# A change to a kernel

A Trainium2 kernel in Tile. Each change is traced through the code before it is run; then its result is given, and at the end why.

## The inputs

From the reference program:

~~~python
kernel_name = 'mk_sandwich_d2_jaxref_r4_773f9b'
~~~

The reference program's inputs, by name, type and shape:

~~~text
L0_attn_hidden_states: float32 [4, 512, 512]
L0_attn_in_proj_w: float32 [1024, 512]
L0_attn_gate_proj_w: float32 [1024, 512]
L0_attn_out_proj_w: float32 [512, 1024]
L0_attn_conv_weight: float32 [1024, 4]
L0_attn_conv_bias: float32 [1024]
L0_attn_dt_w: float32 [16, 64]
L0_attn_dt_b: float32 [16]
L0_attn_A_log: float32 [16, 64]
L0_attn_B: float32 [16, 64]
L0_attn_C: float32 [16, 64]
L0_attn_D: float32 [16, 64]
L0_ffn_gate_weight: float32 [8, 512]
L0_ffn_gate_up_weights: float32 [8, 704, 512]
L0_ffn_down_weights: float32 [8, 512, 352]
L0_ffn_shared_gate_up: float32 [1408, 512]
L0_ffn_shared_down: float32 [512, 704]
L1_attn_Wq: float32 [512, 2048]
L1_attn_Wk: float32 [512, 2048]
L1_attn_Wv: float32 [512, 2048]
L1_attn_Wa: float32 [512, 16]
L1_attn_ba: float32 [16]
L1_attn_Wb: float32 [512, 16]
L1_attn_bb: float32 [16]
L1_attn_Wg: float32 [512, 2048]
L1_attn_Wo: float32 [2048, 512]
L1_attn_qcw: float32 [2048, 4]
L1_attn_qcb: float32 [2048]
L1_attn_kcw: float32 [2048, 4]
L1_attn_kcb: float32 [2048]
L1_attn_vcw: float32 [2048, 4]
L1_attn_vcb: float32 [2048]
L1_attn_ln_w: float32 [128]
L1_attn_ln_b: float32 [128]
L1_ffn_switch_w: float32 [8, 262144]
L1_ffn_switch_b: float32 [8]
L1_ffn_w1: float32 [8, 32, 32]
L1_ffn_b1: float32 [8, 32]
L1_ffn_w2: float32 [8, 32, 32]
L1_ffn_b2: float32 [8, 32]
L1_ffn_w3: float32 [512, 512]
L1_ffn_b3: float32 [512]
~~~

## The kernel

This version passes the check below. Parts that the changes do not touch are left out, as marked.

~~~python
from contextlib import ExitStack
import numpy as np
import concourse.bass as bass
import concourse.tile as tile
from concourse import mybir
from concourse._compat import with_exitstack
F32 = mybir.dt.float32
I32 = mybir.dt.int32
U32 = mybir.dt.uint32
AF = mybir.ActivationFunctionType
ALU = mybir.AluOpType
AX = mybir.AxisListType
ENGINES = [getattr(mybir.EngineType, n) for n in ("PE", "DVE", "Activation", "Pool", "SP")]
P = 128
B, S, D = 4, 512, 512
NT = B * S // P
TPB = S // P
KD = D // P
EPS = 1e-5
CI, H1 = 1024, 16
NCT = CI // P
E, F, NX = 8, 352, 10
FCH = [(0, 128), (128, 128), (256, 96)]
NG = (2 * B * S + E * (P - 1)) // P
H2, CP = 16, P + 1
NPAIR = H2 // 2
BK, NCG = 32, 4
NM = BK // NCG
NB = P // BK
CHUNKS = [(c, j) for c in range(TPB) for j in range(2)]
UNITS = 2 * TPB
E2, HD = 8, 32
def _constants():
    i = np.arange(P)
    eye = np.eye(P)
    parts = {"ident": eye, "center": eye - 1.0 / P}
    row, col = i[:, None], i[None, :]
    parts["unit"] = np.stack(
        [i[:, None] // BK + NCG * np.arange(NM) == n for n in range(BK)], axis=2
    ).reshape(P, -1)
    dpad = np.zeros((P, TPB, CP))
    dpad[i, :, i + 1] = 1.0
    parts["dpad"] = dpad.reshape(P, -1)
    parts["half"] = i[:, None] // HD % 2 == np.arange(2)
    parts["ones"] = np.ones((P, P))
    parts["key"] = np.broadcast_to(E - np.arange(E), (P, E))
    pad1 = np.zeros((P, TPB, CP))
    pad1[:, :, 0] = 1.0
    parts["pad1"] = pad1.reshape(P, -1)
    at, n = {}, 0
# ... lines 51 to 63 stand in the diff
        self.users, self.tile = [], None
    def __call__(self):
        if self.tile is None:
            self.tile = self.make()
        return self.tile
class Op:
    def __init__(self, engine, us, due, trace, after, slots, landing):
        self.engine, self.us, self.due, self.trace = engine, us, due, trace
# ... lines 72 to 78 stand in the diff
    def slot(self, pool, tag, shape, bufs, free=False):
        late = pool is self.late
        def make():
            return (pool[0] if late else pool).tile(list(shape), F32, tag=tag, name=tag, bufs=bufs)
        slot = Slot(make, tag, late)
        queue = self.tags.setdefault(tag, {"bufs": bufs, "order": [], "live": [], "free": free})
        queue["order"].append(slot)
        return slot
    def op(self, engine, us, due, trace, after=(), slots=(), landing=0.0):
        after = [o for o in after if o]
        if any(slot.late for slot in slots):
            after.append(self.opening)
        op = Op(engine, us, due, trace, after, list(slots), landing)
        for slot in op.slots:
            slot.users.append(op)
        self.ops.append(op)
        return op
    def start(self, op, clock):
        at = max(clock, op.ready)
        taken = {}
        for slot in op.slots:
# ... lines 100 to 121 left out
        first = 0
# ... lines 123 to 162 left out
    def trace(self):
        nc, last = self.tc.nc, {}
        for ins in nc.cur_bb.bb.instructions:
            last[ins.engine] = ins.name
        for op in self.sequence():
            known = len(nc.cur_bb.bb.instructions)
            for slot in op.slots:
                slot()
            op.trace()
            for ins in nc.cur_bb.bb.instructions[known:]:
                if ins.engine not in ENGINES:
                    continue
                if ins.engine in last:
                    self.tc.add_manual_dep(
                        ins,
                        last[ins.engine],
                        mybir.DependencyInfo(
                            mybir.DependencyClass.NoSync, mybir.DependencyReason.DATA
                        ),
                        reason="planned order",
                    )
                last[ins.engine] = ins.name
@with_exitstack
def network(ctx: ExitStack, tc: tile.TileContext, a: dict, out: bass.AP):
    nc = tc.nc
    glob = ctx.enter_context(tc.tile_pool(name="glob", bufs=1))
    small = ctx.enter_context(tc.tile_pool(name="small", bufs=4))
    psum = ctx.enter_context(tc.tile_pool(name="psum", bufs=1, space=bass.MemoryType.PSUM))
    dram = ctx.enter_context(tc.tile_pool(name="dram", bufs=2, space=bass.MemoryType.DRAM))
    def ps(tag, shape=(P, 512)):
        return psum.tile(list(shape), F32, tag=tag, name=tag, bufs={"mm": 3, "tr": 3, "sq": 2}[tag])
    x_in = a["x"].rearrange("(i p) d -> i p d", p=P)
    early = ctx.enter_context(ExitStack())
    xp = early.enter_context(tc.tile_pool(name="xp", bufs=1))
    x = [xp.tile([P, D], F32, tag=f"x{i}", name=f"x{i}") for i in range(NT)]
    for i in range(TPB):
# ... lines 199 to 206 stand in the diff
    ident, ones = c("ident"), c("ones")
    xg = dram.tile([NG * P, D], F32, tag="xg", name="xg", bufs=1)
    yg = dram.tile([NG * P, D], F32, tag="yg", name="yg", bufs=1)
    xs = [dram.tile([P, D], F32, tag=f"xs{i}", name=f"xs{i}", bufs=1) for i in range(NT)]
    ys = [dram.tile([P, D], F32, tag=f"ys{i}", name=f"ys{i}", bufs=1) for i in range(NT)]
    mhalf = glob.tile([P, 1], F32, tag="mhalf", name="mhalf")
# ... lines 213 to 215 left out
        mv = small.tile([P, n, 2], F32, tag=f"mv{tag}", name="mv")
        for j, src in enumerate(srcs):
            st = small.tile([P, 6], F32, tag="st", name="st")
            nc.vector.bn_stats(st, src)
            nc.vector.bn_aggr(mv[:, j, :], st)
        rs = small.tile([P, n], F32, tag=f"rs{tag}", name="rs")
# ... lines 222 to 229 left out
        tp = ps("tr")
# ... lines 231 to 233 left out
    def norm_transposed(pool, dst, b):
        tiles = [x[b * TPB + i] for i in range(TPB)]
        mv, rs = stats(tiles, EPS, "x")
        for i in range(TPB):
            xn = pool.tile([P, D], F32, tag="xn", name="xn", bufs=2)
            normalise(xn, tiles[i], mv, rs, i)
            transposed(dst, xn, i)
        return mv, rs
    def residual(pool, i, y):
        mv, rs = stats([y], EPS, "r")
        yn = pool.tile([P, D], F32, tag="xn", name="yn", bufs=2)
        normalise(yn, y, mv, rs, 0)
        nc.gpsimd.tensor_tensor(x[i], x[i], yn, ALU.add)
    def project(dst, w, xT, n=KD):
        for k in range(n):
            nc.tensor.matmul(dst, lhsT=w(k), rhs=xT[:, k, :], start=k == 0, stop=k == n - 1)
    def conv_silu(pool, dst, p, w, bias):
        cv = pool.tile([P, S], F32, tag="cv", name="cv", bufs=2)
        nc.scalar.activation(cv, p, AF.Identity, bias=bias, scale=w[:, 3:4])
        for j in range(1, 4):
            nc.vector.scalar_tensor_tensor(
                cv[:, j:], p[:, : S - j], w[:, 3 - j : 4 - j], cv[:, j:], ALU.mult, ALU.add
            )
        sg = pool.tile([P, S], F32, tag="sg", name="sg", bufs=2)
        nc.scalar.activation(sg, cv, AF.Sigmoid)
        nc.gpsimd.tensor_tensor(dst, cv, sg, ALU.mult)
    def top2(pool, logits, g):
        def t(tag, shape):
            return pool.tile(shape, F32, tag=tag, name=tag, bufs=1)
# ... lines 263 to 270 left out
        ri = t("t2r", [P, g])
        nc.vector.tensor_reduce(ri, e, AX.X, ALU.add)
        nc.vector.reciprocal(ri, ri)
        hots, cur = [], e
        for k in range(2):
# ... lines 276 to 282 left out
            hot = t(f"t2h{k}", [P, g, E])
            nc.vector.tensor_tensor(hot, kk, bc(km), ALU.is_equal)
            hots.append(hot)
            if k == 0:
                cur = t("t2c", [P, g, E])
# ... lines 288 to 298 stand in the diff
            for w, name in ((w_in, "w_in"), (w_gate, "w_gate")):
                src = a[name].rearrange("(k p) c -> p k c", p=P)
                for k in range(KD):
                    nc.scalar.dma_start(w[:, k, :], src[:, k, :])
            src = a["w_out"].rearrange("(k p) d -> p k d", p=P)
            for k in range(0, NCT, 2):
# ... lines 305 to 393 stand in the diff
        with (
            tc.tile_pool(name="w2", bufs=2) as wp,
            tc.tile_pool(name="s2", bufs=1) as sp,
            tc.tile_pool(name="e2", bufs=2) as ep,
# ... lines 398 to 425 left out
                        pg, pu = ps("mm"), ps("mm")
# ... lines 427 to 433 left out
                    pd = ps("tr")
# ... lines 435 to 449 left out
                xT = home.tile([P, KD, S], F32, tag="xT", name="xT")
                norms.append(norm_transposed(sp, xT, b))
                lg = ps("sq")[:, : TPB * E]
# ... lines 453 to 474 left out
            def t(tag, shape, dtype=F32):
                return sp.tile(shape, dtype, tag=tag, name=tag)
# ... lines 477 to 481 left out
            inside = ps("sq")[:, : NT * E]
            nc.tensor.matmul(inside, lhsT=before, rhs=flat, start=True, stop=True)
            totals = ps("sq")[:, : NT * E]
# ... lines 485 to 503 left out
            tiles = t("tiles", [P, E])
# ... lines 505 to 533 left out
                gate = glob.tile([P, NT], F32, tag=f"gate{k}", name="gate")
# ... lines 535 to 550 left out
                xn = sp.tile([P, D], F32, tag="xn", name="row", bufs=2)
# ... lines 552 to 571 left out
                p = ps("tr")
# ... lines 573 to 576 left out
                pg, pu = ps("mm")[:, :F], ps("mm")[:, :F]
# ... lines 578 to 588 left out
                p = ps("tr")
# ... lines 590 to 597 left out
                pd = ps("sq")
# ... lines 599 to 614 left out
    def upper_layer(first):
        with (
            tc.tile_pool(name="b3", bufs=1, reuse_waits="tile") as bp,
            tc.tile_pool(name="p3", bufs=1, reuse_waits="tile") as pl,
        ):
# ... lines 620 to 650 left out
            def slot(tag, shape, bufs):
                return plan.slot(pl, tag, shape, bufs)
# ... lines 653 to 658 left out
            def bank(tag):
                return plan.slot(psum, tag, (P, 512), {"mm": 3, "tr": 3, "sq": 2}[tag], free=True)
# ... lines 661 to 664 left out
            def mm(dst, lhsT, rhs, start=True, stop=True):
                nc.tensor.matmul(dst, lhsT=lhsT, rhs=rhs, start=start, stop=stop)
            def rstd(rs, v, eps):
                nc.gpsimd.tensor_scalar(rs, v, eps, None, ALU.add)
                nc.gpsimd.tensor_tensor(rs, rs, mhalf.to_broadcast(list(rs.shape)), ALU.pow)
            def row_stats(src, where, due, after, us=0.7):
                mv, rs = (plan.slot(pl, n, [P, w], 6, free=True) for n, w in (("mv", 2), ("rs", 1)))
                def aggregate():
                    st = small.tile([P, 6], F32, tag="st", name="st")
# ... lines 674 to 680 stand in the diff
                return op(
                    "DVE",
                    us,
                    due,
                    lambda: nc.vector.tensor_scalar(
                        dst(), src(), mv()[:, 0:1], rs(), ALU.subtract, ALU.mult
                    ),
                    [r, *after],
                    [mv, rs, *where],
                )
            def columns(dst, src, i, due, after):
                tp = bank("tr")
                def turn():
                    for k in range(KD):
                        nc.tensor.transpose(one(tp(), k), one(src(), k), ident)
# ... lines 696 to 707 left out
            def shared_last(due):
# ... lines 709 to 712 left out
                def product(p, w, k, rhs, due, after, slots, stop):
                    return op("PE", 0.88, due, lambda: mm(p(), w(), rhs(), k == 0, stop), after, slots)
# ... lines 715 to 777 left out
                def renew():
                    first["close"]()
                    plan.late.append(
                        ctx.enter_context(
                            tc.tile_pool(name="l3", bufs=1, side="right", reuse_waits="tile")
# ... lines 783 to 785 left out
            def begin(b, due):
                xT = plan.slot(pl, "xT3", [P, KD, S], 3, free=True)
                turned, stored[b] = [], []
                for i in range(TPB):
# ... lines 790 to 820 left out
                    ad = op(
# ... lines 822 to 824 left out
                        lambda xr=xr, yr=yr: nc.gpsimd.tensor_tensor(xr(), xr(), yr(), ALU.add),
# ... lines 826 to 904 left out
                def keep():
                    nc.sync.dma_start(dd()[0], al().rearrange("h c t -> h (c t)"))
                    nc.sync.dma_start(dd()[1], ga())
                kept = op("SP", 0.2, due, keep, [sc], [al, ga, dd], landing=3.0)
                return {"xT": xT, "turned": turned, "dd": dd, "kept": kept, "nb": nb, "scaled": scaled}
# ... lines 910 to 916 stand in the diff
                for k in range(KD):
                    ops.append(
                        op(
                            "PE",
# ... lines 921 to 930 left out
            def prepare(seq, h, blocks, due):
# ... lines 932 to 954 left out
                    [m, seq["nb"]],
                )
# ... lines 957 to 963 stand in the diff
                        (1, qk, lambda: qk()[:, 0, :]),
                        (0, qk, lambda: qk()[:, 1, :]),
                        (2, vT, lambda: vT()),
                    )
                ):
                    d = due + 0.1 * n
                    w, cv, sg = slot("wh", [P, KD * P], 5), slot("cv", [P, S], 2), slot("sg", [P, S], 2)
# ... lines 971 to 974 left out
                    last = op(
# ... lines 976 to 982 left out
                        [p, cv],
                    )
# ... lines 985 to 991 stand in the diff
                                p()[:, : S - t],
                                cw[:, j, h, 3 - t : 4 - t],
                                cv()[:, t:],
# ... lines 995 to 1020 left out
                for half in range(2):
# ... lines 1022 to 1052 left out
                    masked.append(op("DVE", 0.7, due + 0.2, mask, [*pe, sc], [p, lp, m]))
                def give():
                    for n in range(NB):
                        at = q[n]
# ... lines 1057 to 1063 stand in the diff
                hd["kq"] = []
                for j in range(2):
                    hd["kq"].append(
# ... lines 1067 to 1089 left out
                def turn():
                    for cc in range(TPB - 1):
                        nc.tensor.transpose(one(tp(), cc), one(qk()[:, 0, :], cc), ident)
# ... lines 1093 to 1108 left out
            def solve(pair, heads, blocks, yi, free, due):
                lb, xb = slot("lb", [P, BK, BK], 1), slot("xb", [P, NM, BK], 1)
                def take():
                    flat = blocks().rearrange("j c n i t -> (j c n) (i t)")
                    for g in range(NCG):
                        nc.sync.dma_start(
# ... lines 1115 to 1121 stand in the diff
                    0.45,
                    due,
                    lambda: nc.gpsimd.tensor_copy(
                        xb(), c("unit").rearrange("p (m t) -> p m t", m=NM)
# ... lines 1126 to 1129 left out
                for i in range(BK - 1):
# ... lines 1131 to 1145 left out
                    d = due + 0.4 * i / BK
                    last = op("DVE", us, d, multiply, [last, ld], [lb, xb, term])
                    last = op("DVE", us, d, add, [last], [xb, term])
                solved = kept_slot("solved", [BK, NM, NCG, BK])
# ... lines 1150 to 1161 stand in the diff
                    return lps[u // TPB]()[at, u % TPB, 0, cols]
                def view(p, w):
                    return p()[:, : UNITS * w].rearrange("p (u c) -> p u c", c=w)
                turned = []
# ... lines 1166 to 1179 left out
                copies = {0: ("DVE", nc.vector.tensor_copy), 2: ("ACT", nc.scalar.copy)}
# ... lines 1181 to 1200 left out
                ps = {0: bank("tr"), 2: bank("tr")}
                def other(ps=ps):
                    for u in range(UNITS):
                        for n, p in ps.items():
# ... lines 1205 to 1211 stand in the diff
                        due + 0.05,
                        lambda n=n: yi[q[n], :, q[n + 1]],
                        lambda n=n, p=p: view(p, BK)[q[n]],
# ... lines 1215 to 1246 left out
            def recur(heads, yi, inverse, due):
# ... lines 1248 to 1250 left out
                for cc in range(TPB):
# ... lines 1252 to 1258 left out
                    for j, hd in enumerate(heads):
                        vT, lp, kq, gc, kt = hd["tiles"]
                        def error(j=j, p=p, vT=vT, kq=kq, st=st, cc=cc):
                            mm(half(p, j), one(vT(), cc), c("center"), True, not st)
                            if st:
                                mm(half(p, j), kq()[:, 0, cc - 1, :], st()[:, j, :], False, True)
# ... lines 1265 to 1271 stand in the diff
                                [p, r, vT, kq, *([st] if st else [])],
                            )
                        )
# ... lines 1275 to 1301 left out
                                mm(half(p, j), hd["tiles"][4]()[:, cc, :], u()[:, j, :])
# ... lines 1303 to 1308 left out
                            [p, u, st, *(hd["tiles"][4] for hd in heads)],
# ... lines 1310 to 1318 left out
                                        hd["tiles"][3]()[:, cc : cc + 1],
# ... lines 1320 to 1329 left out
                            [p, st, *([old] if old else []), *(hd["tiles"][3] for hd in heads)],
# ... lines 1331 to 1334 left out
                        vT, lp, kq, gc, kt = hd["tiles"]
# ... lines 1336 to 1357 left out
                    for j in range(2):
                        squares = lateslot("squares", [P, P], 1)
                        at = 2 * cc + j
# ... lines 1361 to 1367 stand in the diff
                                    o[cc]()[:, j, :],
                                    AF.Square,
                                    accum_out=ss()[:, at : at + 1],
# ... lines 1371 to 1375 left out
                return o, ss, outs, used
            def finish(seq, pair, o, ss, outs, y, due):
                rs = lateslot("rso", [P, UNITS], 2)
# ... lines 1379 to 1385 stand in the diff
                    h = 2 * pair + j
                    wg, wo = lateslot("wg", [P, KD * P], 2), lateslot("wo", [P, D], 2)
# ... lines 1388 to 1407 left out
                for j in range(2):
# ... lines 1409 to 1426 left out
                    def turn(p=p, j=j):
                        for cc in range(TPB):
                            nc.tensor.transpose(one(p(), cc), o[cc]()[:, j, :], ident)
# ... lines 1430 to 1441 left out
                    gated.append(
                        (
                            oT,
                            op(
# ... lines 1446 to 1448 left out
                                lambda oT=oT, gt=gt: nc.gpsimd.tensor_tensor(
# ... lines 1450 to 1496 left out
            def route(b, y, sums, due):
# ... lines 1498 to 1562 left out
                def t(tag, shape):
                    return lateslot(tag, shape, 1)
# ... lines 1565 to 1579 left out
                def choose():
# ... lines 1581 to 1584 left out
                    for k in range(2):
# ... lines 1586 to 1590 left out
                        if k == 0:
# ... lines 1592 to 1594 left out
                            now = cur()
                    nc.vector.tensor_tensor(
                        tmp(), hot(), ex().unsqueeze(1).to_broadcast([P, 2, E2]), ALU.mult
# ... lines 1598 to 1604 stand in the diff
                        pick(),
                        w12[:, 0].unsqueeze(1).to_broadcast([P, 2, HD, E2]),
                        hot().unsqueeze(2).to_broadcast([P, 2, HD, E2]),
# ... lines 1608 to 1660 left out
            def experts_of(b, r, due):
# ... lines 1662 to 1722 left out
                for i in range(TPB):
# ... lines 1724 to 1748 left out
                    ad = op(
# ... lines 1750 to 1752 left out
                        lambda xf=xf, yn=yn: nc.gpsimd.tensor_tensor(xf(), xf(), yn(), ALU.add),
# ... lines 1754 to 1790 left out
            plan.trace()
    state_space()
    upper_layer(experts())
def _by_channel(v, n):
# ... lines 1795 to 1801 stand in the diff
    dtw = t["L0_attn_dt_w"].reshape(CI)
# ... lines 1803 to 1810 stand in the diff
    for j in range(2):
        gu[j, :, :F] = shared[:, j * F : (j + 1) * F]
# ... lines 1813 to 1830 left out
    k2[:, P + E * NT : P + E * NT + NT] = np.arange(NT) * P
    k2[:, P + E * NT + NT :] = np.arange(NG)
    w12 = np.stack([t["L1_ffn_w1"].transpose(2, 1, 0), t["L1_ffn_w2"].transpose(2, 1, 0)], axis=1)
    b12 = np.stack([t["L1_ffn_b1"].T, t["L1_ffn_b2"].T], axis=1)
# ... lines 1835 to 1841 stand in the diff
        "w_out": t["L0_attn_out_proj_w"].T,
        "wr": _by_channel(t["L0_ffn_gate_weight"].T, KD),
# ... lines 1844 to 1872 left out
~~~

## The check

Each version is built for the chip and then run in the instruction-level simulator with its race detector on. The run must end, and the outputs must be finite and agree with the reference within bounds. A version can fail by a data race, a semaphore race, a deadlock, NaN or inf, wrong values, a read of memory that it has not written, or a refusal by the build. The simulator fills memory that was never written with NaN and refuses most reads of bytes that still belong to an earlier tile. Tile gives a tile its slot at its first write; tiles of one tag take their slots in the order in which the code first writes them, while other ready work may be reordered; a deadlock over slots is found when the kernel is built.

## Change 1, to the kernel above

~~~diff
--- before.py
+++ after.py
@@ -51,13 +51,9 @@
     for name, a in parts.items():
         at[name] = (n, n + a.shape[1])
         n += a.shape[1]
-    sel = np.zeros((H1, NCT, P))
-    for ct in range(NCT):
-        for half in range(2):
-            sel[2 * ct + half, ct, half * 64 : (half + 1) * 64] = 1.0
     packed = np.concatenate([np.asarray(a, np.float32) for a in parts.values()], axis=1)
-    return packed, at, sel.reshape(H1, -1).astype(np.float32)
-CONST, AT, SEL = _constants()
+    return packed, at
+CONST, AT = _constants()
 class Slot:
     def __init__(self, make, tag, late):
         self.make, self.tag, self.late = make, tag, late
@@ -72,7 +68,7 @@
         self.after, self.slots, self.landing = after, slots, landing
         self.then, self.missing, self.ready = [], 0, 0.0
 class Plan:
-    CROSS, DRAIN, AHEAD = 0.2, 0.2, 2.5
+    CROSS, DRAIN, AHEAD = 0.1, 0.2, 2.5
     def __init__(self, tc):
         self.tc, self.ops, self.tags = tc, [], {}
         self.late, self.opening = [], None
@@ -199,8 +195,6 @@
         nc.sync.dma_start(x[i], x_in[i])
     const = glob.tile([P, CONST.shape[1]], F32, tag="const", name="const")
     nc.scalar.dma_start(const, a["const"])
-    for i in range(TPB, NT):
-        nc.sync.dma_start(x[i], x_in[i])
     def c(name):
         lo, hi = AT[name]
         return const[:, lo:hi]
@@ -288,11 +282,9 @@
                 nc.vector.scalar_tensor_tensor(cur, hot, -2.0, e, ALU.mult, ALU.add)
         return e, ri, hots
     def state_space():
-        with tc.tile_pool(name="w1", bufs=1) as wp, tc.tile_pool(name="s1", bufs=2) as sp:
+        with tc.tile_pool(name="w1", bufs=1) as wp, tc.tile_pool(name="s1", bufs=1) as sp:
             prm = wp.tile([P, a["p1"].shape[1]], F32, tag="prm", name="prm")
             nc.scalar.dma_start(prm, a["p1"])
-            sel = wp.tile([H1, NCT * P], F32, tag="sel", name="sel")
-            nc.scalar.dma_start(sel, a["sel"])
             w_in = wp.tile([P, KD, CI], F32, tag="w_in", name="w_in")
             w_gate = wp.tile([P, KD, CI], F32, tag="w_gate", name="w_gate")
             w_out = wp.tile([P, NCT, D], F32, tag="w_out", name="w_out")
@@ -305,89 +297,340 @@
                 nc.scalar.dma_start(w_out[:, k : k + 2, :], src[:, k : k + 2, :])
             cw = prm[:, 0:32].rearrange("p (c k) -> p c k", k=4)
             cb, al, Bc, Cc, Dc = (prm[:, 32 + 8 * j : 40 + 8 * j] for j in range(5))
-            dtw = prm[:, 72:200].rearrange("p (c h) -> p c h", h=H1)
-            dtb = prm[:H1, 200:201]
+            dtw = prm[:, 72 : 72 + NCT * BK].rearrange("p (c h) -> p c h", h=BK)
+            dtb = prm[:, 72 + NCT * BK : 74 + NCT * BK]
             A = wp.tile([P, NCT], F32, tag="A", name="A")
             nc.scalar.activation(A, al, AF.Exp)
             nc.vector.tensor_scalar(A, A, -1.0, None, ALU.mult)
+            BC = wp.tile([P, NCT], F32, tag="BC", name="BC")
+            nc.vector.tensor_tensor(BC, Bc, Cc, ALU.mult)
             zero = wp.tile([P, D], F32, tag="zero", name="zero")
             nc.gpsimd.memset(zero, 0.0)
-            tiles = xg.rearrange("(j p) d -> p j d", p=P)
-            for j in range(0, NG, 13):
-                nc.sync.dma_start(
-                    tiles[:, j : j + 13, :], zero.unsqueeze(1).to_broadcast([P, 13, D])
-                )
+            plan = Plan(tc)
+            op = plan.op
+            HALF, LAST, OUT = 0.4, 0.2, 1.0
+            def slot(tag, shape, bufs):
+                return plan.slot(sp, tag, shape, bufs)
+            def bank(tag):
+                return plan.slot(psum, tag, (P, 512), {"mm": 3, "tr": 3, "sq": 2}[tag], free=True)
+            there = op("LD", 6.0, -9.0, lambda: None)
+            in_there = op("LD", 9.0, -9.0, lambda: None, [there])
+            gate_there = op("LD", 9.0, -9.0, lambda: None, [in_there])
+            out_there = op("LD", 9.0, -9.0, lambda: None, [gate_there])
+            def row_stats(src, where, due, after):
+                mv, rs = (plan.slot(sp, n, [P, w], 6, free=True) for n, w in (("mv", 2), ("rs", 1)))
+                def aggregate():
+                    st = small.tile([P, 6], F32, tag="st", name="st")
+                    nc.vector.bn_stats(st, src())
+                    nc.vector.bn_aggr(mv(), st)
+                def rstd():
+                    nc.gpsimd.tensor_scalar(rs(), mv()[:, 1:2], EPS, None, ALU.add)
+                    nc.gpsimd.tensor_tensor(rs(), rs(), mhalf, ALU.pow)
+                v = op("DVE", 0.9, due, aggregate, after, [mv, *where])
+                return mv, rs, op("POOL", 0.95, due, rstd, [v], [mv, rs])
+            def normalised(dst, src, st, where, due, us):
+                mv, rs, ready = st
+                return op(
+                    "DVE",
+                    us,
+                    due,
+                    lambda: nc.vector.tensor_scalar(
+                        dst(), src(), mv()[:, 0:1], rs(), ALU.subtract, ALU.mult
+                    ),
+                    [ready],
+                    [mv, rs, *where],
+                )
+            def product(p, lhsT, rhs, first, last, due, after, slots, us=0.88):
+                return op(
+                    "PE",
+                    us,
+                    due,
+                    lambda: nc.tensor.matmul(p(), lhsT=lhsT(), rhs=rhs(), start=first, stop=last),
+                    after,
+                    slots,
+                )
+            def clear(j, due):
+                tiles = xg.rearrange("(j p) d -> p j d", p=P)
+                op(
+                    "SP",
+                    0.42,
+                    due,
+                    lambda: nc.sync.dma_start(
+                        tiles[:, j : j + 3, :], zero.unsqueeze(1).to_broadcast([P, 3, D])
+                    ),
+                )
+            def decay_steps(half, X, made, d):
+                cts = sorted(X)
+                zp, zs = bank("sq"), slot("zs", [P, S], 1)
+                def steps():
+                    for j, ct in enumerate(cts):
+                        nc.tensor.matmul(
+                            zp()[j * BK : (j + 1) * BK, :],
+                            lhsT=dtw[:, ct, :],
+                            rhs=X[ct](),
+                            start=True,
+                            stop=True,
+                        )
+                last = op("PE", 2.3, d, steps, list(made.values()), [zp, zs, *X.values()])
+                last = op("ACT", 0.6, d, lambda: nc.scalar.copy(zs(), zp()), [last], [zp, zs])
+                zd, dd = (plan.slot(dram, n, [2 * NB, S], 2) for n in ("zd", "dtd"))
+                def store():
+                    for j in range(NB):
+                        nc.sync.dma_start(zd()[j * 2 : j * 2 + 2, :], zs()[j * BK : j * BK + 2, :])
+                last = op("SP", 1.7, d, store, [last], [zs, zd], landing=1.5)
+                z, w, s, q, r = (slot(n, [P, BK], 1) for n in ("sz", "sw", "ss", "sq", "sr"))
+                last = op(
+                    "SP",
+                    0.42,
+                    d,
+                    lambda: nc.sync.dma_start(z(), zd().rearrange("h (c t) -> (h c) t", t=BK)),
+                    [last],
+                    [zd, z],
+                    landing=2.5,
+                )
+                def before():
+                    nc.vector.tensor_scalar(z(), z(), dtb[:, half : half + 1], None, ALU.add)
+                    nc.vector.tensor_scalar(w(), z(), -1.0, None, ALU.mult)
+                    nc.vector.tensor_tensor(w(), w(), z(), ALU.min)
+                last = op("DVE", 0.4, d, before, [last], [z, w])
+                last = op(
+                    "ACT", 2.8, d, lambda: nc.scalar.activation(w(), w(), AF.Exp), [last], [w]
+                )
+                def softplus():
+                    nc.vector.tensor_scalar(s(), w(), 2.0, None, ALU.add)
+                    nc.vector.reciprocal(s(), s())
+                    nc.vector.tensor_tensor(s(), s(), w(), ALU.mult)
+                    nc.vector.tensor_tensor(q(), s(), s(), ALU.mult)
+                    nc.vector.tensor_scalar(r(), q(), 1.0 / 17.0, None, ALU.mult)
+                    for n in (15, 13, 11, 9, 7, 5, 3):
+                        nc.vector.scalar_tensor_tensor(r(), r(), 1.0 / n, q(), ALU.add, ALU.mult)
+                    nc.vector.scalar_tensor_tensor(r(), r(), 1.0, s(), ALU.add, ALU.mult)
+                    nc.vector.tensor_scalar(z(), z(), 0.0, 0.5, ALU.max, ALU.mult)
+                    nc.vector.tensor_tensor(r(), r(), z(), ALU.add)
+                    nc.vector.tensor_scalar(r(), r(), 2.0, None, ALU.mult)
+                last = op("DVE", 2.5, d, softplus, [last], [z, w, s, q, r])
+                kept = op(
+                    "SP",
+                    0.42,
+                    d,
+                    lambda: nc.sync.dma_start(dd().rearrange("h (c t) -> (h c) t", t=BK), r()),
+                    [last],
+                    [r, dd],
+                    landing=1.5,
+                )
+                return kept, dd
+            def sequence(b, due):
+                xT = slot("xT", [P, KD, S], 2)
+                turned = []
+                for i in range(TPB):
+                    xi = x[b * TPB + i]
+                    ld = there
+                    if b:
+                        ld = op(
+                            "SP",
+                            0.42,
+                            due - 0.8,
+                            lambda xi=xi, i=i: nc.sync.dma_start(xi, x_in[b * TPB + i]),
+                            landing=3.5,
+                        )
+                    d = due - 0.3 + 0.02 * i
+                    xn = slot("xn", [P, D], 2)
+                    st = row_stats(lambda xi=xi: xi, [xn], d, [ld])
+                    no = normalised(xn, lambda xi=xi: xi, st, [xn], d, 0.55)
+                    tp = bank("tr")
+                    def turn(tp=tp, xn=xn):
+                        for k in range(KD):
+                            nc.tensor.transpose(
+                                tp()[:, k * P : (k + 1) * P], xn()[:, k * P : (k + 1) * P], ident
+                            )
+                    t = op("PE", 0.6, d, turn, [no], [tp, xn, xT])
+                    turned.append(
+                        op(
+                            "ACT",
+                            0.6,
+                            d,
+                            lambda tp=tp, i=i: nc.scalar.copy(
+                                xT()[:, :, i * P : (i + 1) * P],
+                                tp().rearrange("p (k t) -> p k t", k=KD),
+                            ),
+                            [t],
+                            [tp, xT],
+                        )
+                    )
+                def projection(w, ready, ct, d, into):
+                    p, last = bank("mm"), None
+                    for k in range(KD):
+                        last = product(
+                            p,
+                            lambda k=k: w[:, k, ct * P : (ct + 1) * P],
+                            lambda k=k: xT()[:, k, :],
+                            k == 0,
+                            k == KD - 1,
+                            d,
+                            [*turned, ready, last],
+                            [p, xT, *into],
+                        )
+                    return p, last
+                G, gated = [], []
+                for half in range(2):
+                    cts = range(half * NB, half * NB + NB)
+                    at = due + (LAST if b == B - 1 else HALF) * half
+                    X, made = {}, {}
+                    for ct in cts:
+                        d = at + 0.03 * (ct % NB)
+                        cv, sg = slot("cv", [P, S], 2), slot("sg", [P, S], 2)
+                        xc = slot("X", [P, S], 9)
+                        p, last = projection(w_in, in_there, ct, d, [cv, sg, xc])
+                        last = op(
+                            "ACT",
+                            0.78,
+                            d,
+                            lambda p=p, cv=cv, ct=ct: nc.scalar.activation(
+                                cv(), p(), AF.Identity, bias=cb[:, ct : ct + 1], scale=cw[:, ct, 3:4]
+                            ),
+                            [last],
+                            [p, cv],
+                        )
+                        for t in range(1, 4):
+                            last = op(
+                                "DVE",
+                                0.75,
+                                d,
+                                lambda p=p, cv=cv, ct=ct, t=t: nc.vector.scalar_tensor_tensor(
+                                    cv()[:, t:],
+                                    p()[:, : S - t],
+                                    cw[:, ct, 3 - t : 4 - t],
+                                    cv()[:, t:],
+                                    ALU.mult,
+                                    ALU.add,
+                                ),
+                                [last],
+                                [p, cv],
+                            )
+                        last = op(
+                            "ACT",
+                            0.63,
+                            d,
+                            lambda cv=cv, sg=sg: nc.scalar.activation(sg(), cv(), AF.Sigmoid),
+                            [last],
+                            [cv, sg],
+                        )
+                        X[ct] = xc
+                        made[ct] = op(
+                            "POOL",
+                            1.3,
+                            d,
+                            lambda cv=cv, sg=sg, xc=xc: nc.gpsimd.tensor_tensor(
+                                xc(), cv(), sg(), ALU.mult
+                            ),
+                            [last],
+                            [cv, sg, xc],
+                        )
+                    kept, dd = decay_steps(half, X, made, at + 0.15)
+                    gates = {}
+                    for ct in cts:
+                        d = at + 0.15 + 0.03 * (ct % NB)
+                        g = slot("G", [P, S], 16)
+                        p, last = projection(w_gate, gate_there, ct, d, [g])
+                        G.append(g)
+                        gates[ct] = op(
+                            "ACT",
+                            0.6,
+                            d,
+                            lambda p=p, g=g: nc.scalar.activation(g(), p(), AF.Sigmoid),
+                            [last],
+                            [p, g],
+                        )
+                    dps, das = ([slot(n, [P, S], m) for _ in cts] for n, m in (("dp", 5), ("da", 6)))
+                    d = at + 0.3
+                    loads = []
+                    for ct, dp in zip(cts, dps):
+                        def spread(ct=ct, dp=dp):
+                            h = 2 * (ct % NB)
+                            nc.sync.dma_start(
+                                dp(), dd()[h : h + 2].unsqueeze(1).to_broadcast([2, P // 2, S])
+                            )
+                        loads.append(op("SP", 0.42, d, spread, [kept], [dd, dp], landing=3.0))
+                    def decays(cts=cts, dps=dps, das=das):
+                        for ct, dp, da in zip(cts, dps, das):
+                            nc.scalar.activation(da(), dp(), AF.Exp, scale=A[:, ct : ct + 1])
+                    ready = op("ACT", 5.1, d, decays, loads, [*dps, *das])
+                    for n, ct in enumerate(cts):
+                        xc, g, dp, da = X[ct], G[ct], dps[n], das[n]
+                        d = at + 0.3 + 0.05 * n
+                        st = slot("state", [P, S], 2)
+                        last = op(
+                            "DVE",
+                            0.7,
+                            d,
+                            lambda dp=dp, xc=xc, ct=ct: nc.vector.scalar_tensor_tensor(
+                                dp(), dp(), BC[:, ct : ct + 1], xc(), ALU.mult, ALU.mult
+                            ),
+                            [ready, made[ct]],
+                            [dp, xc],
+                        )
+                        last = op(
+                            "DVE",
+                            1.3,
+                            d,
+                            lambda dp=dp, da=da, st=st: nc.vector.tensor_tensor_scan(
+                                st(), da(), dp(), 0.0, ALU.mult, ALU.add
+                            ),
+                            [last],
+                            [dp, da, st],
+                        )
+                        last = op(
+                            "DVE",
+                            0.7,
+                            d,
+                            lambda st=st, xc=xc, ct=ct: nc.vector.scalar_tensor_tensor(
+                                st(), xc(), Dc[:, ct : ct + 1], st(), ALU.mult, ALU.add
+                            ),
+                            [last],
+                            [st, xc],
+                        )
+                        gated.append(
+                            op(
+                                "POOL",
+                                1.3,
+                                d,
+                                lambda g=g, st=st: nc.gpsimd.tensor_tensor(
+                                    g(), st(), g(), ALU.mult
+                                ),
+                                [last, gates[ct]],
+                                [g, st],
+                            )
+                        )
+                for i in range(TPB):
+                    n, d = b * TPB + i, due + OUT + 0.08 * i + (0.3 if b == B - 2 else 0.0)
+                    po, last, yn = bank("sq"), None, slot("yn", [P, D], 2)
+                    for ct in range(NCT):
+                        last = product(
+                            po,
+                            lambda ct=ct, i=i: G[ct]()[:, i * P : (i + 1) * P],
+                            lambda ct=ct: w_out[:, ct, :],
+                            ct == 0,
+                            ct == NCT - 1,
+                            d,
+                            [*gated, out_there, last],
+                            [po, G[ct], yn],
+                        )
+                    st = row_stats(po, [po, yn], d, [last])
+                    no = normalised(yn, po, st, [po, yn], d, 0.82)
+                    ad = op(
+                        "POOL",
+                        1.3,
+                        d,
+                        lambda n=n, yn=yn: nc.gpsimd.tensor_tensor(x[n], x[n], yn(), ALU.add),
+                        [no],
+                        [yn],
+                    )
+                    op("SP", 0.42, d, lambda n=n: nc.sync.dma_start(xs[n], x[n]), [ad], landing=3.0)
             for b in range(B):
-                xT = sp.tile([P, KD, S], F32, tag="xT", name="xT")
-                norm_transposed(sp, xT, b)
-                X = []
-                for ct in range(NCT):
-                    p = ps("mm")
-                    project(p, lambda k: w_in[:, k, ct * P : (ct + 1) * P], xT)
-                    xc = sp.tile([P, S], F32, tag="X", name="X", bufs=12)
-                    conv_silu(sp, xc, p, cw[:, ct, :], cb[:, ct : ct + 1])
-                    X.append(xc)
-                zp = ps("sq")[:H1, :]
-                for ct in range(NCT):
-                    nc.tensor.matmul(
-                        zp, lhsT=dtw[:, ct, :], rhs=X[ct], start=ct == 0, stop=ct == NCT - 1
-                    )
-                dt = softplus(sp, zp, dtb)
-                G = []
-                for ct in range(NCT):
-                    p = ps("mm")
-                    project(p, lambda k: w_gate[:, k, ct * P : (ct + 1) * P], xT)
-                    g = sp.tile([P, S], F32, tag="G", name="G", bufs=10)
-                    nc.scalar.activation(g, p, AF.Sigmoid)
-                    G.append(g)
-                for ct in range(NCT):
-                    one = slice(ct, ct + 1)
-                    dp = ps("tr")
-                    nc.tensor.matmul(
-                        dp, lhsT=sel[:, ct * P : (ct + 1) * P], rhs=dt, start=True, stop=True
-                    )
-                    da = sp.tile([P, S], F32, tag="da", name="da")
-                    nc.scalar.activation(da, dp, AF.Exp, scale=A[:, one])
-                    u = sp.tile([P, S], F32, tag="u", name="u")
-                    nc.vector.scalar_tensor_tensor(u, dp, Bc[:, one], X[ct], ALU.mult, ALU.mult)
-                    st = sp.tile([P, S], F32, tag="state", name="state")
-                    nc.vector.tensor_tensor_scan(st, da, u, 0.0, ALU.mult, ALU.add)
-                    dx = sp.tile([P, S], F32, tag="dx", name="dx")
-                    nc.scalar.activation(dx, X[ct], AF.Identity, scale=Dc[:, one])
-                    nc.vector.scalar_tensor_tensor(dx, st, Cc[:, one], dx, ALU.mult, ALU.add)
-                    nc.gpsimd.tensor_tensor(G[ct], dx, G[ct], ALU.mult)
-                for i in range(TPB):
-                    po = ps("sq")
-                    for ct in range(NCT):
-                        nc.tensor.matmul(
-                            po,
-                            lhsT=G[ct][:, i * P : (i + 1) * P],
-                            rhs=w_out[:, ct, :],
-                            start=ct == 0,
-                            stop=ct == NCT - 1,
-                        )
-                    residual(sp, b * TPB + i, po)
-                    nc.sync.dma_start(xs[b * TPB + i], x[b * TPB + i])
-    def softplus(pool, zp, bias):
-        def t(tag):
-            return pool.tile([H1, S], F32, tag=tag, name=tag, bufs=1)
-        z, w, s, q, r = t("sz"), t("sw"), t("ss"), t("sq_"), t("sr")
-        nc.vector.tensor_scalar(z, zp, bias, None, ALU.add)
-        nc.scalar.activation(w, zp, AF.Abs, bias=bias)
-        nc.scalar.activation(w, w, AF.Exp, scale=-1.0)
-        nc.vector.tensor_scalar(s, w, 2.0, None, ALU.add)
-        nc.vector.reciprocal(s, s)
-        nc.vector.tensor_tensor(s, s, w, ALU.mult)
-        nc.vector.tensor_tensor(q, s, s, ALU.mult)
-        nc.vector.tensor_scalar(r, q, 1.0 / 17.0, None, ALU.mult)
-        for n in (15, 13, 11, 9, 7, 5, 3):
-            nc.vector.scalar_tensor_tensor(r, r, 1.0 / n, q, ALU.add, ALU.mult)
-        nc.vector.scalar_tensor_tensor(r, r, 1.0, s, ALU.add, ALU.mult)
-        nc.vector.tensor_scalar(z, z, 0.0, 0.5, ALU.max, ALU.mult)
-        nc.vector.tensor_tensor(r, r, z, ALU.add)
-        dt = pool.tile([H1, S], F32, tag="dt", name="dt", bufs=2)
-        nc.vector.tensor_scalar(dt, r, 2.0, None, ALU.mult)
-        return dt
+                sequence(b, float(b))
+            for j in range(NG // 3):
+                clear(3 * j, 0.8 + 0.2 * j)
+            plan.trace()
     def experts():
         later = ctx.enter_context(ExitStack())
         lp = later.enter_context(tc.tile_pool(name="t2", bufs=1, side="right"))
@@ -674,7 +917,7 @@
                     nc.vector.bn_stats(st, src())
                     nc.vector.bn_aggr(mv(), st)
                 s = op("DVE", us + 0.2, due, aggregate, after, [mv, *where])
-                r = op("POOL", 0.85, due, lambda: rstd(rs(), mv()[:, 1:2], EPS), [s], [mv, rs])
+                r = op("POOL", 0.95, due, lambda: rstd(rs(), mv()[:, 1:2], EPS), [s], [mv, rs])
                 return mv, rs, r
             def normalised(dst, src, st, where, due, us=0.66, after=()):
                 mv, rs, r = st
@@ -910,7 +1153,7 @@
             def load(dst, src, due, after=(), landing=3.5, view=lambda v: v, slots=()):
                 def fetch():
                     nc.sync.dma_start(view(dst()), src() if callable(src) else src)
-                return op("SP", 0.1, due, fetch, after, [dst, *slots], landing=landing)
+                return op("SP", 0.42, due, fetch, after, [dst, *slots], landing=landing)
             def projected(w, weight, seq, due, after, into):
                 p = bank("mm")
                 ops = []
@@ -957,7 +1200,7 @@
                 def scan():
                     flat = m().rearrange("p c t -> p (c t)")
                     nc.vector.tensor_tensor_scan(flat, ag()[:, 0, :], flat, 0.0, ALU.mult, ALU.add)
-                sc = op("DVE", 1.35, due, scan, [d1, ld], [m, ag])
+                sc = op("DVE", 1.25, due, scan, [d1, ld], [m, ag])
                 done = {}
                 for n, (j, dst, view) in enumerate(
                     (
@@ -985,7 +1228,7 @@
                     for t in range(1, 4):
                         last = op(
                             "DVE",
-                            0.68,
+                            0.75,
                             d,
                             lambda p=p, cv=cv, j=j, t=t: nc.vector.scalar_tensor_tensor(
                                 cv()[:, t:],
@@ -1057,7 +1300,7 @@
                         nc.sync.dma_start(
                             blocks()[h % 2, :, n].rearrange("c i t -> i c t"), lp()[at, :, 0, at]
                         )
-                hd["given"] = op("SP", 0.3, due + 0.2, give, masked, [lp, blocks], landing=2.5)
+                hd["given"] = op("SP", 1.8, due + 0.2, give, masked, [lp, blocks], landing=1.4)
                 kq, gc = slot("kq", [P, 2, TPB - 1, P], 4), slot("gc", [P, TPB], 4)
                 def g():
                     return ag()[:, 1, :].rearrange("p (c t) -> p c t", c=TPB)
@@ -1115,7 +1358,7 @@
                             lb()[g * BK : (g + 1) * BK].rearrange("p i t -> p (i t)"), flat
                         )
                 ld = op(
-                    "SP", 0.3, due, take, [hd["given"] for hd in heads], [lb, blocks], landing=3.0
+                    "SP", 1.75, due, take, [hd["given"] for hd in heads], [lb, blocks], landing=3.4
                 )
                 last = op(
                     "POOL",
@@ -1150,12 +1393,12 @@
                 def give():
                     for g in range(NCG):
                         nc.sync.dma_start(solved()[:, :, g, :], xb()[g * BK : (g + 1) * BK])
-                gv = op("SP", 0.3, due + 0.4, give, [last], [xb, solved], landing=2.5)
+                gv = op("SP", 2.5, due + 0.4, give, [last], [xb, solved], landing=1.4)
                 def back():
                     view = solved().rearrange("(u n) m g t -> n (m g) u t", n=NB)
                     for n in range(NB):
                         nc.sync.dma_start(yi[q[n], :, q[n]], view[n])
-                return op("SP", 0.3, due + 0.4, back, [gv, *free], [solved], landing=3.0)
+                return op("SP", 1.85, due + 0.4, back, [gv, *free], [solved], landing=0.5)
             def merge(heads, yi, solved, free, due):
                 lps = [hd["lp"] for hd in heads]
                 def lower(u, at, cols):
@@ -1205,7 +1448,7 @@
                             m = n + 1
                             mm(view(p, BK)[q[n], u, :], wt()[q[m], u, :], yi[q[m], u, q[m]])
                         mm(view(ps[0], BK)[q[1], u, :], yi[q[1], u, q[1]], wt()[q[1], u, :])
-                pe = op("PE", 1.4, due + 0.05, other, one_side, [*ps.values(), wt])
+                pe = op("PE", 1.55, due + 0.05, other, one_side, [*ps.values(), wt])
                 level = [
                     moved(
                         n,
@@ -1265,7 +1508,7 @@
                         pe.append(
                             op(
                                 "PE",
-                                0.42 if st else 0.16,
+                                0.53 if st else 0.27,
                                 d,
                                 error,
                                 [state, hd["v"], hd["kq"][0] if st else None],
@@ -1361,7 +1604,7 @@
                         outs.append(
                             op(
                                 "ACT",
-                                0.5,
+                                0.35,
                                 d + 0.15,
                                 lambda cc=cc, j=j, at=at, squares=squares: nc.scalar.activation(
                                     squares(),
@@ -1379,7 +1622,7 @@
                 def scale():
                     rstd(rs(), ss(), EPS)
                     nc.gpsimd.tensor_scalar(rs(), rs(), -(float(P) ** 0.5), None, ALU.mult)
-                sc = op("POOL", 2.2, due, scale, outs, [ss, rs])
+                sc = op("POOL", 2.4, due, scale, outs, [ss, rs])
                 gates, gated = [], []
                 ws, wos = [], []
                 for j in range(2):
@@ -1598,7 +1841,7 @@
                     )
                     nc.vector.tensor_reduce(gate(), tmp(), AX.X, ALU.add)
                     nc.vector.tensor_scalar(gate(), gate(), ri(), None, ALU.mult)
-                v = op("DVE", 2.8, d, choose, [v], [ri, ex, mk, kk, cur, hot, tmp, gate])
+                v = op("DVE", 3.4, d, choose, [v], [ri, ex, mk, kk, cur, hot, tmp, gate])
                 mask = c("half")
                 def inner():
                     nc.vector.tensor_tensor(
@@ -1795,7 +2038,7 @@
     return v.reshape(n, P, -1).transpose(1, 0, 2).reshape(P, -1)
 def _arrays(t):
     f = np.float32
-    p1 = np.zeros((P, 201), f)
+    p1 = np.zeros((P, 74 + NCT * BK), f)
     p1[:, 0:32] = _by_channel(t["L0_attn_conv_weight"], NCT)
     for j, name in enumerate(("conv_bias", "A_log", "B", "C", "D")):
         p1[:, 32 + 8 * j : 40 + 8 * j] = _by_channel(t[f"L0_attn_{name}"].reshape(CI), NCT)
@@ -1803,8 +2046,9 @@
     for ct in range(NCT):
         for half in range(2):
             r = slice(half * 64, half * 64 + 64)
-            p1[r, 72 + ct * H1 + 2 * ct + half] = dtw[ct * P + half * 64 :][:64]
-    p1[:H1, 200] = t["L0_attn_dt_b"]
+            p1[r, 72 + ct * BK + half] = dtw[ct * P + half * 64 :][:64]
+    for half in range(2):
+        p1[:, 72 + NCT * BK + half] = t["L0_attn_dt_b"][half * 8 + np.arange(P) // 16]
     shared = t["L0_ffn_shared_gate_up"].T
     gu = np.empty((NX, D, 2 * F), f)
     dn = np.empty((NX, F, D), f)
@@ -1835,7 +2079,6 @@
     arrays = {
         "x": t["L0_attn_hidden_states"].reshape(B * S, D),
         "const": CONST,
-        "sel": SEL,
         "p1": p1,
         "w_in": t["L0_attn_in_proj_w"].T,
         "w_gate": t["L0_attn_gate_proj_w"].T,
~~~

### Trace

1. The hunks in order:
   - Constants: `SEL` is dropped, along with its build loop.
   - `CROSS` goes from 0.2 to 0.1.
   - The `x` loads for tiles 4..15 leave the prologue.
   - `state_space` is rewritten as a `Plan`. It touches pool `s1` (tags xT, xn, cv, sg, X, G, dp, da, zs, state, yn, sz..sr, mv, rs), DRAM tags `zd` and `dtd`, and PSUM mm/tr/sq. `sel` is gone, `BC` is new, and `softplus` becomes a local.
   - `upper_layer`: only `us` and `landing` numbers change.
   - `p1`: widened, with the dt weights re-laid. The `sel` array is removed.

2. Which waits went with the removed code? There were no explicit semaphores. Tile derives its waits from traced order, so the new question is whether `after` always puts a writer before its reader. `trace` walks `self.sequence()`, whose lines are left out. The printed use in the upper layer shows that `after` is what orders producers there.

3. `x` for b >= 1: `nc.sync.dma_start(xi, x_in[b * TPB + i])` is traced before `row_stats(..., [ld])`. For b=1, i=0 that is x[4]; for b=3, i=3 it is x[15]. For b=0, x[0..3] still load in the prologue. `ad` adds into x[n] only after the output chain, which follows `turned`, and then `xs[n]` is stored after `[ad]`. All 16 tiles are written before any read.

4. Dt weights: the width is 74 + 8*32 = 330. `dtw` is columns 72..327 and `dtb` is 328..329. Host column `72 + ct*BK + half` holds the weights of head 2ct+half in rows half*64 onward. The four matmuls write `zp()[j*32:(j+1)*32]` with lhsT [128,32] and N=512, so one bank is filled at partitions 0, 32, 64 and 96. Does each `start=True` wipe a neighbour? The Trainium skill's PSUM page says the clear covers the bank only on the quadrants written, and that different column tiles may share a bank. Each group is a single matmul on its own quadrant. All 128 partitions get written, so `nc.scalar.copy(zs(), zp())` reads no stale row; columns 2..31 of each weight block are zeros from `np.zeros`.

5. Head layout: `store` puts zs rows 32j, 32j+1 in zd rows 2j, 2j+1, for j=0..3, which covers all 8 rows. The load `(h c) t` with t=32 gives partition 16h+c, 128 partitions in all. The bias `dt_b[half*8 + p//16]` agrees, with a last index of 8+7=15. `r` goes back to `dd` in the same layout. Channel tile ct reads rows 2(ct%4) and the next, 64 copies each, just as the removed `sel` did.

6. Softplus: `min(-z, z)` is -|z|, then Exp. The series has the same coefficients, z is max(z,0)/2, and the sum is doubled. This equals the old function. `w` is written by DVE before ACT reads it, by `[last]`.

7. Recurrence: u becomes dt*(B*C)*X and the scan is linear, so the state is already multiplied by the per-channel C. D*X is then added. The old form was C*h + D*X, so the values agree to rounding. `dp()` is overwritten in place only after `ready`, that is after `decays` has read it.

8. Closures: `ct=ct, dp=dp`, `g=g, st=st`, `n=n, yn=yn` are bound as defaults. In `projection` and `decay_steps` the names are function arguments or locals. In the output loop `ct=ct, i=i` are bound, and G belongs to one call of `sequence`. No late binding slips in.

9. Output product: each of the 8 matmuls waits on `[*gated, out_there, last]`, so every gate tile is finished. `start` is at ct=0 and `stop` at ct=7, in a bank of its own. DVE reads at most one PSUM tensor per instruction, and POOL touches only SBUF, such as `x[n]`, `yn`, `st` and `g`. The operands are legal.

10. Tags: `slot("sq", [P, BK], 1)` shares the key "sq" of `self.tags` with `bank("sq")`. Does this break slots? `setdefault` keeps the first entry, from `zp = bank("sq")`, with bufs 2 and free. The planner then counts q against the PSUM limit, which is stricter for banks. For q itself it would allow two live, where the pool has one. Yet q is used by the one `softplus` op only, and those run on DVE in traced order, so the second q waits for an instruction already ahead of it. The actual tiles come from `pool.tile` of different pools. It costs time, not a cycle.

11. Other slots: `decays` holds four da out of 6 and four dp out of 5. In the next half, dp and da come free by scans that need nothing later. X 9 and G 16 cover two halves and two sequences respectively. cv and sg are reserved at the first projection op, ahead of their first write, so the plan holds them longer than Tile does. A cyclic wait finds no foothold.

12. Space, per partition:
    - w1: 1344 + 49152 + 64 + 2048 = 52608.
    - s1: 16384 (xT) + 12288 (xn, cv, sg) + 18432 (X) + 32768 (G) + 10240 (dp) + 12288 (da) + 2048 (zs) + 8192 (state, yn) + 640 + about 384 = 113664.
    - x: 32768. const: 1682 floats, about 6752.
    - Sum: 205792, against about 212992 usable, leaving some 7 KiB for the small tiles of `small` and `glob`. It fits.

13. Clears: NG = 5112//128 = 39, and 13 chunks of 3 cover 0..38. `zero` is set before the trace. All are traced before `experts()`, so its scatters are ordered after them.

14. Open points. `spread` gives a [128,512] destination a [2,64,512] source: element counts and order match, but the shapes do not, and no printed line shows whether the builder accepts that. The engine name "LD" enters the planner, whose engine table may be in the left-out lines; its trace is `lambda: None`, and `trace` adds no instruction for it. Neither shows a failure.

15. The `us` edits change only planned order. `after` is untouched, so correctness there is unaffected. `a["sel"]` has no remaining printed reader.

16. Weighing: no printed line yields a race, an unwritten read or a wrong value. The riskiest new access is the DRAM round trip through `dd`, closed by `[kept]` in `loads`, which gives Tile the write before the read. The residual risk is a build refusal over step 14. The forecast is a pass.

Verdict before the run: it passes the check (chance of passing: 73 in 100).

### Result

The version produced NaN or inf.

~~~text
NonfiniteError: dtd_495 has 65536 nan elements, 100%
~~~

## Trying a fix

The message reports 65536 NaN elements in `dtd_495`, 100%. That is 128 * 512, the count `spread` moves when it repeats two rows of a `dtd` tile 64 times. `spread` binds `ct` and `dp` as defaults but looks up `dd` only when `plan.trace()` runs it. By then `kept, dd = decay_steps(...)` has run for both halves, so half 0 also reads half 1's tile. Its edge `[kept]` and its slot list name half 0's tile, so nothing puts half 1's store first, and memory never written is read. Step 8 passed over this name. A repair must give each `spread` its own half's tile; binding it there suffices, since edges and slots already agree. The other printed closures of `state_space` bind their loop names or use names local to one call.

~~~diff
--- before.py
+++ after.py
@@ -546,5 +546,5 @@
                     loads = []
                     for ct, dp in zip(cts, dps):
-                        def spread(ct=ct, dp=dp):
+                        def spread(ct=ct, dp=dp, dd=dd):
                             h = 2 * (ct % NB)
                             nc.sync.dma_start(
~~~

With `dd=dd` each `spread` reads the tile that its own `kept` stored, and Tile sees that write before the read. No space or slot is added, and the early creation of half 1's `dtd` tile disappears. What remains is what the NaN may have hidden, such as wrong values of the recurrence. Those were traced without a fault, so a pass is likely. Chance of passing: 90 in 100.

The patched version passed the check.

The run confirms that `dd=dd` cures the fault: each half now reads the tile that its own `kept` stored, and the check then finds nothing further. Nothing is given up: no planned edge or space is added, the waits that Tile now derives for half 0's reads are ones they need, and the rest of the change stands. No other printed closure of `state_space` needs the same mend. The run does not test single hunks alone, and the patched version was not run on a chip.

## Why change 1 failed

The rule is Python's late binding of closure variables, so it comes from the code. Before the change, `state_space` issued each instruction inside its loop, so every name held the current trip's value. A chip would be harmed too (not run): half 0 would take leftover DRAM bytes, or, after half 1's store, the steps of heads 8 to 15.

The trace in hindsight. Step 8 went wrong. It closed with "No late binding slips in" after listing bound defaults and the names local to `projection` and `decay_steps`, without listing the names that `spread` uses unbound. The neighbouring `decays(cts=cts, dps=dps, das=das)` binds every per-half name it uses, which shows the gap, and `trace`, with its `op.trace()`, was printed.

Step 5's row arithmetic is right, but its last sentence held only for half 1. Step 16 rested the pass on `[kept]`, which in half 0 orders a different tile from the one read, so its claim that no printed line yields an unwritten read or a wrong value was false. Step 14's open question on the `[2, 64, 512]` source was no build refusal, since the patched version passed. The space sum of step 12 and the 39 blocks, cleared in 13 chunks, of step 13 recount correctly.

To carry over. When a loop body becomes deferred closures, list every free name in each closure and check that any name reassigned before the closure runs, where the earlier value is meant, is fixed when the closure is made, as a default or as an argument or local of one call; a dependency list evaluated at once can name a different tile from the one the body reads later.
